# A change to a kernel

A Trainium2 kernel in raw Bass. Each change is traced through the code before it is run; then its result is given, and at the end why.

## The inputs

From the reference program:

~~~python
kernel_name = 'mk_xattn_ffn_d1_seqx_r8_15c625'
~~~

The reference program's inputs, by name, type and shape:

~~~text
x: float32 [64, 128, 128]
ctx_1024: float32 [64, 120, 128]
mask_BxS2_bf0: bool [64, 120]
L0_xattn_wq: float32 [128, 128]
L0_xattn_bq: float32 [128]
L0_xattn_wk: float32 [128, 128]
L0_xattn_bk: float32 [128]
L0_xattn_wv: float32 [128, 128]
L0_xattn_bv: float32 [128]
L0_xattn_wo: float32 [128, 128]
L0_xattn_bo: float32 [128]
L0_ffn_gate_w: float32 [128, 8]
L0_ffn_bias: float32 [8]
L0_ffn_up_w: float32 [8, 128, 512]
L0_ffn_up_b: float32 [8, 512]
L0_ffn_down_w: float32 [8, 512, 128]
L0_ffn_down_b: float32 [8, 128]
L0_ffn_sw_up: float32 [128, 512]
L0_ffn_sb_up: float32 [512]
L0_ffn_sw_down: float32 [512, 128]
L0_ffn_sb_down: float32 [128]
~~~

## The kernel

This version passes the check below. Parts that the changes do not touch are left out, as marked.

~~~python
from contextlib import ExitStack
import numpy as np
import concourse.bass as bass
from concourse import mybir
F32 = mybir.dt.float32
F32R = mybir.dt.float32r
BF16 = mybir.dt.bfloat16
U8 = mybir.dt.uint8
I32 = mybir.dt.int32
ALU = mybir.AluOpType
ACT = mybir.ActivationFunctionType
AX = mybir.AxisListType
NB, LQ, LK, D = 64, 128, 120, 128
NE, FF = 8, 512
GB = 4
NG = NB // GB
T = GB * LQ
TK = GB * LK
BIG = float(2.0 ** 100)
EPS = 1e-5
SCALE = float(1.0 / np.sqrt(8.0))
TOK = NB * LQ
NT = 2 * TOK // T + NE - 1
REGION = TOK + T
XROWS = NE * REGION + (NE - 1) * T
RW = 140
R_W, R_ID = 128, 136
WW = 2064
W_UPL, W_DNH, W_DNL, W_UPB, W_DNB, W_OH = 512, 1024, 1536, 2048, 2052, 2056
PORTIONS = ((0, 4), (4, 8), (8, 12), (12, 14), (14, 16))
PORTION_OF = [p for p, (a, z) in enumerate(PORTIONS) for _ in range(a, z)]
PB = 4 * max(z - a for a, z in PORTIONS)
EARLY = 6
TILES = ([("shared", n) for n in range(EARLY)] + [("routed", r) for r in range(NT)]
         + [("shared", n) for n in range(EARLY, NG)])
R0 = EARLY
LATE0 = EARLY + NT
NX, NP, NR, RG, NWT, NXT, NWS, NYO, NF = 5, 8, 3, 5, 4, 3, 4, 3, 3
C_ID, C_TRIL, C_CAUS, C_ONES, C_PRIO, C_MJ, C_SEL = 0, 128, 256, 384, 512, 520, 524
C_BASE, C_TAU, C_EO, C_REG, C_N = 540, 548, 588, 597, 606
RANK, SCAN = 18, 14
def constants():
    c = np.zeros((128, C_N), np.float32)
    p = np.arange(128)
    c[:, C_ID:C_ID + 128] = np.eye(128)
    c[:, C_TRIL:C_TRIL + 128] = p[:, None] <= p[None, :]
    c[:LK, C_CAUS:C_CAUS + 128] = np.where(p[:LK, None] > p[None, :], -BIG, 0.0)
    c[LK, C_CAUS:C_CAUS + 128] = 1.0
    j = np.arange(4)[:, None]
    c[:, C_ONES:C_ONES + 128] = (np.arange(32)[None, :] // 8 == j).astype(np.float32).reshape(-1)
    c[:, C_PRIO:C_PRIO + 8] = 8.0 - np.arange(8)
    c[:, C_MJ:C_MJ + 4] = (p[:, None] // 8) % 4 == np.arange(4)
    c[:, C_SEL:C_SEL + 16] = (p[:, None] % 32) // 2 == np.arange(16)
    c[:, C_BASE:C_BASE + 8] = REGION * np.arange(8) - 1
    c[:, C_TAU:C_TAU + NT] = np.arange(NT)
    c[:, C_EO:C_EO + 9] = 128 * np.minimum(np.arange(9), 7)
    c[:, C_REG:C_REG + 9] = REGION * np.arange(9)
    return c
def ids():
    p = np.arange(128, dtype=np.int32)[:, None]
    return np.concatenate([p + 128 * np.arange(NB, dtype=np.int32), TOK + 4 * p + np.arange(4, dtype=np.int32)], 1).astype(np.int32)
def stage_order():
    plan = []
    def at(slot, stage, n, i=0):
        time = 7.0 * slot if slot <= 64 else 448 + 4.0 * (slot - 64)
        plan.append((time, len(plan), stage, n, i))
# ... lines 67 to 115 left out
    for ti, (kind, n) in enumerate(TILES):
        def on(k, stage, i=0, ti=ti):
            plan.append((t0 + step * (4 * ti + k), len(plan), stage, ti, i))
# ... lines 119 to 132 left out
        if kind == "routed":
            on(8.8, "yo")
            on(8.9, "add")
        elif ti < R0:
            on(8.8, "yo")
            on(8.9, "acc_w")
        else:
            on(8.8, "finT")
# ... lines 141 to 143 left out
            if 0 <= e < EARLY:
                on(6.0, "f_load", 1)
                on(9.8, "finE")
                on(9.9, "out", 1)
    return [(s, n, i) for _, _, s, n, i in sorted(plan)]
EMPTIES = {"xT": ("xTs", 1), "k": ("k", 1), "q": ("q", 1), "V": ("V", 1), "A": ("A", 4), "nmT": ("R", 1),
           "B": ("B", 4), "PV": ("norm", 1), "wo": ("x1", 1), "x2T": ("x2Ts", 1), "router": ("router", 1),
           "rank": ("place", 1), "up": ("gelu", 1), "down": ("ye", 1), "t_xT": ("t_xs", 1), "yT": ("yo", 1), "bo": ("bo", 1), "vis": ("vis", 1)}
def bank_table(order):
    spare, table = [(i, None) for i in range(8)], {}
    freed_by = {v: k for k, (v, _) in EMPTIES.items()}
    freed_by["finT"] = "yT"
    for stage, n, i in [("vis", 0, 0), ("bo", 0, 0)] + order:
        if stage in EMPTIES and not (stage == "down" and i):
            table[stage, n, i] = [spare.pop(0) for _ in range(EMPTIES[stage][1])]
        if stage in freed_by and not (stage == "R" and i < 3):
            had = (freed_by[stage], n, 0 if stage == "R" else i)
            for g, (b, _) in enumerate(table.get(had, [])):
                spare.append((b, had + (g,)))
    return table
def xattn_moe_kernel(nc, x, ctxT, mask, maskT, wqT, wkT, wvT, woT, bqT, bkT, bvT, bo, gate_w, gbias,
                     up_w, down_w, wtail, sw_up, sb_upT, sw_down, sb_downT, consts, idc, out):
    m_dram = nc.dram_tensor("m_scratch", (NB, LK), BF16, kind="Internal").ap()
    x1_dram = nc.dram_tensor("x1_scratch", (TOK, D), F32, kind="Internal").ap()
    xs_dram = nc.dram_tensor("xs_scratch", (XROWS, RW), F32, kind="Internal").ap()
    acc_dram = nc.dram_tensor("acc_scratch", (TOK + T, D), F32, kind="Internal").ap()
    w_dram = nc.dram_tensor("w_scratch", (NE * 128, WW), F32, kind="Internal").ap()
    order = stage_order()
    bank_of = bank_table(order)
    fins = [(s, n) for s, n, _ in order if s in ("finT", "finE")]
    fin_of = {key: f for f, key in enumerate(fins)}
    def fin_group(f):
        stage, ti = fins[f]
        return TILES[ti][1] if stage == "finT" else ti - LATE0 - 2
    with ExitStack() as ctx:
        def sb(name, shape, dt=F32):
            return ctx.enter_context(nc.sbuf_tensor(name, shape, dt))
        def sem(name):
            return ctx.enter_context(nc.semaphore(name))
        def f(ap):
            return ap.bitcast(F32)
        banks = [ctx.enter_context(nc.psum_tensor(f"bank{i}", [128, 512], F32)) for i in range(8)]
        con = sb("con", [128, C_N])
# ... lines 187 to 190 left out
        idt = sb("idt", [128, NB + 4], I32)
# ... lines 192 to 204 left out
        poison = sb("poison", [128, NB])
        pz = sb("pz", [128, NB])
        pt_ = sb("pt_", [128, 2])
# ... lines 208 to 211 left out
        bqk = sb("bqk", [128, 2])
# ... lines 213 to 234 left out
        R_ = [sb(f"R{i}", [128, 4, 128], F32R) for i in range(NR)]
        rs = sb("rs", [128, 128])
        on = sb("on", [128, 128])
        oc = sb("oc", [128, 1])
        oT_ = [sb(f"oT{i}", [128, 128]) for i in range(2)]
        x2t = sb("x2t", [128, NG, T])
        er = sb("er", [128, NB, NE])
        s1 = sb("s1", [128, PB, NE])
# ... lines 243 to 246 left out
        m1 = sb("m1", [128, PB])
        m2 = sb("m2", [128, PB])
        pm = sb("pm", [128, PB])
        run = sb("run", [128, NE])
# ... lines 251 to 267 left out
        padc = sb("padc", [128, 4, RW])
        zero = x2t[:, 14, :]
# ... lines 270 to 274 left out
        ws_ = [sb(f"ws{i}", [128, 4]) for i in range(NWS)]
        ti_ = [sb(f"ti{i}", [128, 4], I32) for i in range(NWS)]
        am = sb("am", [128, 4])
        ar = sb("ar", [128, 4])
        with ExitStack() as attention:
            def asb(name, shape, dt=F32):
                return attention.enter_context(nc.sbuf_tensor(name, shape, dt))
# ... lines 282 to 288 left out
        def room(name, floats, used):
            if floats > used:
                sb(name, [128, floats - used])
# ... lines 292 to 298 left out
        yo_ = [sb(f"yo{i}", [128, 4, 128]) for i in range(NYO)]
        fa_ = [sb(f"fa{i}", [128, GB, 128]) for i in range(NF)]
        room("room_v", 2 * 16 * 160, (NYO + NF) * T)
        fx_ = [sb(f"fx{i}", [128, GB, 128]) for i in range(NF)]
        room("room_p", NP * 512, NF * T)
        xt_ = [sb(f"xt{i}", [128, 4, RW]) for i in range(NXT)]
        wt_ = [sb("wt0", [128, WW], F32R)]
# ... lines 306 to 310 left out
        d_con, d_small, d_vis, d_km8, d_km, d_mk, d_sh, d_wtl, d_z, d_trash = map(
            sem, ("d_con", "d_small", "d_vis", "d_km8", "d_km", "d_mk", "d_sh", "d_wtl", "d_z", "d_trash"))
# ... lines 313 to 315 left out
        d_stg, d_wst, d_pad, d_add = map(sem, ("d_stg", "d_wst", "d_pad", "d_add"))
        d_accw = [sem(f"d_accw{i}") for i in range(NYO)]
# ... lines 318 to 320 left out
        d_f = [sem(f"d_f{i}") for i in range(NF)]
        d_out = [sem(f"d_out{i}") for i in range(NF)]
        p_set, p_vz, p_rs1, p_rs2, p_xb, p_cut, p_wl, p_lo = map(
            sem, ("p_set", "p_vz", "p_rs1", "p_rs2", "p_xb", "p_cut", "p_wl", "p_lo"))
        v_set, v_id, v_bm, v_bob, v_km, v_vis, v_poi = map(sem, ("v_set", "v_id", "v_bm", "v_bob", "v_km", "v_vis", "v_poi"))
# ... lines 326 to 328 left out
        v_top, v_pos, v_idx, v_bar, v_tab = map(sem, ("v_top", "v_pos", "v_idx", "v_bar", "v_tab"))
        v_xl, v_id2, v_wm, v_ws, v_lo, v_ye, v_yo, v_fa, v_fin = map(
            sem, ("v_xl", "v_id2", "v_wm", "v_ws", "v_lo", "v_ye", "v_yo", "v_fa", "v_fin"))
# ... lines 332 to 337 left out
        SCATTERS = [sum(2 * 4 * (z - a) for p, (a, z) in enumerate(PORTIONS) if p % 2 == par) for par in range(2)]
        block = ctx.enter_context(nc.Block())
        @block.sync
        def _(e):
            def load_x(n):
                e.dma_start(x_[n % NX][:, :, :], x[GB * n:GB * n + GB].rearrange("b q d -> q b d")).then_inc(d_x[n % NX], 16)
            def load_ctx(n):
                e.dma_start(cx_[n % 2][:, :], ctxT[:, TK * n:TK * n + TK]).then_inc(d_cx[n % 2], 16)
# ... lines 346 to 348 left out
            for dst, src in ((wk[:, :], wkT), (wq[:, :], wqT), (wv[:, :], wvT), (wo[:, :], woT), (gw[:, :], gate_w),
                             (gb[:, :], gbias), (bv[:, :], bvT), (bob[:, :], bo.partition_broadcast(128)),
                             (bqk[:, 0:1], bqT), (bqk[:, 1:2], bkT), (idt[:, :], idc)):
                e.dma_start(dst, src).then_inc(d_small, 16)
            e.dma_start(visi[0:LK, :], maskT).then_inc(d_vis, 16)
            e.dma_start(km8[:, :], mask).then_inc(d_km8, 16)
            load_x(1)
# ... lines 356 to 360 left out
            e.dma_start(m_dram, km[:, :]).then_inc(d_km, 16)
            e.wait_ge(d_km, 16)
            e.dma_start(mrow[LK:LK + 1, :, :], m_dram.unsqueeze(0)).then_inc(d_mk, 16)
            e.wait_ge(p_set, 5)
            for n in range(EARLY, NG + 1):
                e.dma_start(acc_dram[T * n:T * n + T].rearrange("(p c) h -> p (c h)", c=4), zero).then_inc(d_z, 16)
            e.wait_ge(v_set, 1)
            for r in range(NE - 1):
                e.dma_start(xs_dram[NE * REGION + T * r:NE * REGION + T * r + T].rearrange("(p c) w -> p c w", c=4),
                            padc[:, :, :]).then_inc(d_trash, 16)
            for stage, n, i in order:
# ... lines 372 to 409 left out
                elif stage == "t_loadw":
# ... lines 411 to 419 left out
                    row = e.value_load(tab[0:1, NT + r:NT + r + 1], min_val=0, max_val=128 * (NE - 1))
                    e.dma_start(f(wt_[r % NWT][:, :]), w_dram[bass.ds(row, 128)]).then_inc(d_wt[r % NWT], 16)
                elif stage == "acc_w":
                    e.wait_ge(v_yo, n + 1)
                    e.dma_start(acc_dram[T * n:T * n + T].rearrange("(b q) d -> q b d", b=GB), yo_[n % NYO][:, :, :]).then_inc(d_accw[n % NYO], 16)
                elif stage == "f_load":
                    ff = fin_of["finE" if i else "finT", n]
                    g = fin_group(ff)
                    if ff == 0:
                        e.wait_ge(d_add, 64 * NT)
                        for q in range(NYO):
                            e.wait_ge(d_accw[q], 16 * ((EARLY - 1 - q) // NYO + 1))
                        for r in range(NX):
                            e.wait_ge(d_x1[r], 16 * ((NG - 1 - r) // NX + 1))
                    if ff >= NF:
                        e.wait_ge(d_out[ff % NF], 16 * (ff // NF))
                        e.wait_ge(v_fin, 7 * (ff - NF + 1))
                    e.dma_start(fa_[ff % NF][:, :, :], acc_dram[T * g:T * g + T].rearrange("(b q) d -> q b d", b=GB)).then_inc(d_f[ff % NF], 16)
                    e.dma_start(fx_[ff % NF][:, :, :], x1_dram[T * g:T * g + T].rearrange("(b q) d -> q b d", b=GB)).then_inc(d_f[ff % NF], 16)
                elif stage == "out":
                    ff = fin_of["finE" if i else "finT", n]
# ... lines 441 to 443 left out
            for r in range(NF):
                e.wait_ge(d_out[r], 16 * ((NG - 1 - r) // NF + 1))
            e.wait_ge(d_z, 16 * (NG + 1 - EARLY))
        @block.scalar
        def _(e):
            e.wait_ge(d_con, 16)
            e.wait_ge(v_bm, 2)
            for stage, n, i in order:
# ... lines 452 to 523 left out
                elif stage == "x2Ts":
                    bk = banks[bank_of["x2T", n, 0][0][0]]
                    e.wait_ge(m_x2T, n + 1)
                    if n == 8:
                        e.wait_ge(d_wst, 16 * NE)
                        e.wait_ge(p_wl, 2 * (NE + 1))
                    if n == 14:
                        e.wait_ge(d_z, 16 * (NG + 1 - EARLY))
                    e.activation(x2t[:, n, :], bk[:, :], ACT.Copy).then_inc(a_x2T, 1)
                elif stage == "router":
                    bk = banks[bank_of["router", n, 0][0][0]]
# ... lines 535 to 569 left out
        def _(e):
            def layer_norm_stats(n, src, stats, agg, var, s_st, s_ag, s_ve, s_rs, s_nb):
                e.wait_ge(s_nb, n)
                for b in range(GB):
                    e.bn_stats(stats[:, b, :], src[:, b, :]).then_inc(s_st, 1)
                e.wait_ge(s_st, 4 * (n + 1))
                for b in range(GB):
                    e.bn_aggr(agg[:, b, :], stats[:, b, :]).then_inc(s_ag, 1)
                e.wait_ge(s_ag, 4 * (n + 1))
                e.wait_ge(s_rs, n)
                e.tensor_scalar(var[:, :], agg[:, :, 1], EPS, None, ALU.add).then_inc(s_ve, 1)
            e.wait_ge(d_small, 176)
            e.wait_ge(p_set, 4)
            e.tensor_copy(padc[:, :, R_ID].bitcast(I32), idt[:, NB:NB + 4]).then_inc(v_set, 1)
            e.wait_ge(d_con, 16)
            e.tensor_copy(causb[:, :], con[:, C_CAUS:C_CAUS + 128]).then_inc(v_id, 1)
            e.tensor_copy(trilb[:, :], con[:, C_TRIL:C_TRIL + 128]).then_inc(v_id, 1)
            for c in range(2):
                e.tensor_scalar(bmj[:, c, :], mj, bqk[:, c:c + 1], None, ALU.mult).then_inc(v_bm, 1)
# ... lines 589 to 599 left out
            e.wait_ge(v_poi, 3)
            e.tensor_scalar(pt_[:, 0:1], pt_[:, 1:2], -1.0, 1.0, ALU.mult, ALU.add).then_inc(v_poi, 1)
            e.tensor_scalar(sc[:, :], pt_[:, 1:2], SCALE, None, ALU.mult).then_inc(v_poi, 1)
            e.tensor_scalar(poison[:, :], pz[:, :], pt_[:, 1:2], 10.0, ALU.mult, ALU.mult).then_inc(v_poi, 1)
            e.wait_ge(v_poi, 6)
            e.tensor_tensor(pz[:, :], poison[:, :], poison[:, :], ALU.subtract).then_inc(v_poi, 1)
            e.tensor_scalar(padb[0:LK, :], visu[0:LK, :], -1e30, pt_[0:LK, 1:2], ALU.mult, ALU.mult).then_inc(v_poi, 1)
            bk = banks[bank_of["bo", 0, 0][0][0]]
            e.wait_ge(m_bo, 1)
            e.tensor_tensor(bob[:, :], bk[:, 0:128], bob[:, :], ALU.add).then_inc(v_bob, 1)
            for stage, n, i in order:
# ... lines 611 to 664 left out
                elif stage == "route":
                    a, z = GB * PORTIONS[n][0], GB * PORTIONS[n][1]
                    N = z - a
                    r0 = RANK * n
                    def bc(v):
                        return v[:, 0:N].unsqueeze(2).to_broadcast([128, N, NE])
                    prio = con[:, C_PRIO:C_PRIO + 8].unsqueeze(1).to_broadcast([128, N, NE])
                    S1, S2, EQ, M = s1[:, 0:N, :], s2[:, 0:N, :], eq[:, 0:N, :], Mb[:, 0:N, :]
                    def first_of(at, src, m, hot):
                        e.wait_ge(v_top, r0 + at)
                        e.tensor_reduce(m[:, 0:N], src, AX.X, ALU.max).then_inc(v_top, 1)
                        e.wait_ge(v_top, r0 + at + 1)
                        e.tensor_tensor(EQ, src, bc(m), ALU.is_equal).then_inc(v_top, 1)
                        e.wait_ge(v_top, r0 + at + 2)
                        e.tensor_tensor(EQ, EQ, prio, ALU.mult).then_inc(v_top, 1)
                        e.wait_ge(v_top, r0 + at + 3)
                        e.tensor_reduce(pm[:, 0:N], EQ, AX.X, ALU.max).then_inc(v_top, 1)
                        e.wait_ge(v_top, r0 + at + 4)
                        e.tensor_tensor(oh[:, hot, 0:N, :], EQ, bc(pm), ALU.is_equal).then_inc(v_top, 1)
                    if i == 0:
# ... lines 685 to 690 left out
                        first_of(2, S1, m1, 0)
# ... lines 692 to 694 left out
                    elif i == 1:
                        first_of(8, S2, m2, 1)
# ... lines 697 to 699 left out
                    else:
# ... lines 701 to 710 left out
                        e.scalar_tensor_tensor(out=rows[:, 0:N, R_W:R_W + 8], in0=S1, scalar=0.1, in1=bc(m2),
                                               op0=ALU.mult, op1=ALU.mult).then_inc(v_top, 1)
                        e.tensor_copy(rows[:, 0:N, R_ID].bitcast(I32), idt[:, a:z]).then_inc(v_idx, 1)
                elif stage == "place":
                    a, z = GB * PORTIONS[n][0], GB * PORTIONS[n][1]
                    N = z - a
# ... lines 717 to 721 left out
                    e.wait_ge(p_set, 8)
# ... lines 723 to 749 left out
                elif stage == "tiles":
                    e.wait_ge(v_pos, SCAN * len(PORTIONS))
                    e.wait_ge(p_set, 11)
                    e.tensor_tensor(cnt[:, :], rowrun[0:1, :], con[0:1, C_BASE:C_BASE + 8], ALU.subtract).then_inc(v_bar, 1)
                    e.tensor_scalar(tab[:, 2 * NT:2 * NT + NE], rowrun[0:1, :], 1.0, None, ALU.add).then_inc(v_tab, 1)
                    e.wait_ge(v_bar, 1)
# ... lines 756 to 795 left out
                elif stage == "t_w":
# ... lines 797 to 800 left out
                    e.tensor_tensor(wtmp[:, :, :], xt_[r % NXT][:, :, R_W:R_W + 8],
                                    f(wt_[r % NWT][:, W_OH:W_OH + 8]).unsqueeze(1).to_broadcast([128, 4, NE]), ALU.mult).then_inc(v_wm, 1)
                    e.wait_ge(v_wm, r + 1)
                    if r >= NWS:
                        e.wait_ge(v_yo, R0 + r - NWS + 1)
                        e.wait_ge(d_add, 64 * (r - NWS + 1))
                    e.tensor_copy(ti_[r % NWS][:, :], xt_[r % NXT][:, :, R_ID].bitcast(I32)).then_inc(v_id2, 1)
                    e.tensor_reduce(ws_[r % NWS][:, :], wtmp[:, :, :], AX.X, ALU.add).then_inc(v_ws, 1)
                elif stage == "lo" and n < LATE0:
                    e.wait_ge(a_hi, k + 1)
# ... lines 811 to 823 left out
                elif stage == "yo":
# ... lines 825 to 827 left out
                    if n == 0:
                        e.wait_ge(m_PV, NB)
                    if NYO <= n < NYO + R0:
                        e.wait_ge(d_accw[n % NYO], 16 * (n // NYO))
                    elif n >= NYO:
                        e.wait_ge(d_add, 64 * (n - NYO - R0 + 1))
                    if kind == "routed":
                        e.wait_ge(v_ws, r + 1)
                        e.tensor_tensor(yo_[n % NYO][:, :, :], bk, ws_[r % NWS][:, :].unsqueeze(2).to_broadcast([128, 4, 128]), ALU.mult).then_inc(v_yo, 1)
                    else:
                        e.tensor_copy(yo_[n % NYO][:, :, :], bk).then_inc(v_yo, 1)
                elif stage in ("finT", "finE"):
                    ff = fin_of[stage, n]
                    fa, fx = fa_[ff % NF][:, :, :], fx_[ff % NF]
                    e.wait_ge(d_f[ff % NF], 32 * (ff // NF + 1))
                    if stage == "finT":
                        e.wait_ge(m_yT, n + 1)
                        bk = banks[bank_of["yT", n, 0][0][0]][:, :].rearrange("p (c h) -> p c h", c=4)
                        e.tensor_tensor(fa, bk, fa, ALU.add).then_inc(v_fa, 1)
                        e.wait_ge(v_fa, n - LATE0 + 1)
                    e.wait_ge(v_fin, 7 * ff)
                    e.tensor_reduce(am[:, :], fa, AX.X, ALU.max, apply_absolute_value=True).then_inc(v_fin, 1)
                    e.wait_ge(v_fin, 7 * ff + 1)
                    e.tensor_scalar(am[:, :], am[:, :], 1e-6, None, ALU.add).then_inc(v_fin, 1)
                    e.wait_ge(v_fin, 7 * ff + 2)
# ... lines 853 to 858 left out
        def _(e):
            e.memset(onesb[:, :], 1.0).then_inc(p_set, 1)
            e.memset(nhalf[:, :], -0.5).then_inc(p_set, 1)
            e.memset(f(onesr[:, :]), 1.0).then_inc(p_set, 1)
            e.memset(padc[:, :, :], 0.0).then_inc(p_set, 1)
            e.memset(zero, 0.0).then_inc(p_set, 1)
            e.memset(one1[:, :], 1.0).then_inc(p_set, 1)
            e.memset(sA[:, 0:16, :], 0.0).then_inc(p_set, 1)
            e.memset(sB[:, 0:16, :], 0.0).then_inc(p_set, 1)
# ... lines 868 to 875 left out
            for stage, n, i in order:
# ... lines 877 to 906 left out
                elif stage == "scatter":
                    rows, idx = x2r_[n % 2], idx_[n % 2]
                    if i == 0:
                        e.wait_ge(v_pos, SCAN * (n + 1))
                        e.wait_ge(v_top, RANK * (n + 1))
                        e.wait_ge(v_idx, n + 1)
                        e.wait_ge(a_xh2, GB * PORTIONS[n][1])
                    for c in range(2):
                        e.indirect_dma_start(xs_dram, bass.IndirectOffsetOnAxis(ap=idx[:, c, i:i + 1], axis=0), rows[:, i, :],
                                             None).then_inc(d_sc[n % 2], 16)
                elif stage == "add":
                    r = TILES[n][1]
                    e.wait_ge(v_yo, n + 1)
                    if r:
                        e.wait_ge(d_add, 64 * r)
                    else:
                        e.wait_ge(d_z, 16 * (NG + 1 - EARLY))
                        for q in range(NYO):
                            e.wait_ge(d_accw[q], 16 * ((EARLY - 1 - q) // NYO + 1))
                    for c in range(4):
                        e.indirect_dma_start(acc_dram, bass.IndirectOffsetOnAxis(ap=ti_[r % NWS][:, c:c + 1], axis=0),
                                             yo_[n % NYO][:, c, :], None, compute_op=ALU.add).then_inc(d_add, 16)
# ... lines 929 to 934 left out
        def _(e):
            def emptied(had):
                if had is None:
                    return
                stage, n, i, g = had
                t = GB * n + i
                if stage == "vis":
                    e.wait_ge(v_poi, 2)
                elif stage == "bo":
                    e.wait_ge(v_bob, 1)
                elif stage == "xT":
                    e.wait_ge(a_xT, n + 1)
                elif stage == "k":
                    e.wait_ge(a_K, 5 * (n + 1))
                elif stage == "q":
                    e.wait_ge(a_Q, 5 * (n + 1))
                elif stage == "V":
                    e.wait_ge(a_V, n + 1)
                elif stage == "A":
                    e.wait_ge(v_mx, 4 * t + g + 1)
                elif stage == "nmT":
                    e.wait_ge(v_R, 4 * (n + 1))
                elif stage == "B":
                    e.wait_ge(a_ex, 4 * t + g + 1)
                elif stage == "PV":
                    e.wait_ge(v_on, t + 1)
                elif stage == "wo":
                    e.wait_ge(v_x1, t + 1)
                elif stage == "x2T":
                    e.wait_ge(a_x2T, n + 1)
                elif stage == "router":
                    e.wait_ge(a_er, n + 1)
                elif stage == "rank":
                    e.wait_ge(v_pos, SCAN * n + 9)
                elif stage == "up":
                    e.wait_ge(a_ge, 4 * n + i + 1)
                elif stage == "down":
                    e.wait_ge(v_ye, n + 1)
                elif stage == "t_xT":
                    e.wait_ge(v_xl, n + 1)
                elif stage == "yT" and n < LATE0:
                    e.wait_ge(v_yo, n + 1)
                elif stage == "yT":
                    e.wait_ge(v_fa, n - LATE0 + 1)
            def take(stage, n, i):
                (b, had), = bank_of[stage, n, i]
                emptied(had)
                return banks[b]
# ... lines 983 to 989 left out
            e.wait_ge(d_small, 176)
            e.matmul(bk[:, 0:128], bv[:, 0:1].to_broadcast([128, 128]), wo[:, :], start=True, stop=True).then_inc(m_bo, 1)
            e.wait_ge(d_con, 16)
            for stage, n, i in order:
# ... lines 994 to 1069 left out
                elif stage == "router":
                    bk = take(stage, n, i)
                    e.wait_ge(a_x2T, n + 1)
                    e.wait_ge(p_set, 6)
# ... lines 1074 to 1078 left out
                elif stage == "rank":
                    bk = take(stage, n, i)
                    N = 8 * GB * (PORTIONS[n][1] - PORTIONS[n][0])
                    M = Mb[:, 0:N // 8, :].rearrange("p b e -> p (b e)")
# ... lines 1083 to 1126 left out
def kernel(**inputs):
    import concourse.bacc as bacc
    from concourse.bass_utils import run_bass_kernel_spmd
    def a(name):
        return np.asarray(inputs[name])
    def c(v):
        return np.ascontiguousarray(v)
    mask = c(a("mask_BxS2_bf0")).view(np.uint8)
    wtail = np.zeros((NE, 128, WW - W_UPB), np.float32)
    wtail[:, :, 0:4] = a("L0_ffn_up_b").reshape(NE, 4, 128).transpose(0, 2, 1)
    wtail[:, :, 4] = a("L0_ffn_down_b")
    wtail[:, :, W_OH - W_UPB:W_OH - W_UPB + NE] = np.eye(NE)[:, None, :]
    arrays = {
# ... lines 1140 to 1161 left out
        "idc": ids(),
# ... lines 1163 to 1165 left out
    for name, v in arrays.items():
        feeds[f"in_{name}"] = v
        args.append(nc.dram_tensor(f"in_{name}", v.shape, mybir.dt.from_np(v.dtype), kind="ExternalInput").ap())
    args.append(nc.dram_tensor("out_0", (NB, LQ, D), F32, kind="ExternalOutput").ap())
# ... lines 1170 to 1173 left out
~~~

## The check

Each version is built for the chip and then run in the instruction-level simulator with its race detector on. The run must end, and the outputs must be finite and agree with the reference within bounds. A version can fail by a data race, a semaphore race, a deadlock, NaN or inf, wrong values, a read of memory that it has not written, or a refusal by the build. The simulator fills memory that was never written with NaN and refuses most reads of bytes that still belong to an earlier tile. The race detector takes semaphore waits and drains, with what follows from them, as order. Queue order serves between TensorE's matmuls and transposes, except in the row-tile case below; on another engine it does not order a compute instruction's write after an earlier compute instruction's read, whatever the distance. It also counts as data races, when nothing orders them, two engines on one PSUM bank and 32-partition quadrant, reads included; two matmuls from different row tiles of one tiling mode into one bank and quadrant; and two Pool instructions in which different Q7 cores both read or both write the same 16 partitions, the cores being counted from each operand's start partition. A wait on an engine's compute instruction covers its earlier compute instructions. Most reads of SBUF or PSUM bytes last written under another tensor's name are refused, padding included.

## Change 1, to the kernel above

~~~diff
--- before.py
+++ after.py
@@ -24,9 +24,9 @@
 REGION = TOK + T
 XROWS = NE * REGION + (NE - 1) * T
 RW = 140
-R_W, R_ID = 128, 136
+R_W, R_F, R_ID = 128, 136, 137
 WW = 2064
-W_UPL, W_DNH, W_DNL, W_UPB, W_DNB, W_OH = 512, 1024, 1536, 2048, 2052, 2056
+W_UPL, W_DNH, W_DNL, W_UPB, W_DNB, W_F, W_OH = 512, 1024, 1536, 2048, 2052, 2053, 2056
 PORTIONS = ((0, 4), (4, 8), (8, 12), (12, 14), (14, 16))
 PORTION_OF = [p for p, (a, z) in enumerate(PORTIONS) for _ in range(a, z)]
 PB = 4 * max(z - a for a, z in PORTIONS)
@@ -37,7 +37,7 @@
 LATE0 = EARLY + NT
 NX, NP, NR, RG, NWT, NXT, NWS, NYO, NF = 5, 8, 3, 5, 4, 3, 4, 3, 3
 C_ID, C_TRIL, C_CAUS, C_ONES, C_PRIO, C_MJ, C_SEL = 0, 128, 256, 384, 512, 520, 524
-C_BASE, C_TAU, C_EO, C_REG, C_N = 540, 548, 588, 597, 606
+C_BASE, C_TAU, C_EO, C_REG, C_TOK, C_PAD, C_N = 540, 548, 588, 597, 606, 670, 674
 RANK, SCAN = 18, 14
 def constants():
     c = np.zeros((128, C_N), np.float32)
@@ -55,10 +55,9 @@
     c[:, C_TAU:C_TAU + NT] = np.arange(NT)
     c[:, C_EO:C_EO + 9] = 128 * np.minimum(np.arange(9), 7)
     c[:, C_REG:C_REG + 9] = REGION * np.arange(9)
+    c[:, C_TOK:C_TOK + NB] = p[:, None] + LQ * np.arange(NB)
+    c[:, C_PAD:C_PAD + 4] = TOK + 4 * p[:, None] + np.arange(4)
     return c
-def ids():
-    p = np.arange(128, dtype=np.int32)[:, None]
-    return np.concatenate([p + 128 * np.arange(NB, dtype=np.int32), TOK + 4 * p + np.arange(4, dtype=np.int32)], 1).astype(np.int32)
 def stage_order():
     plan = []
     def at(slot, stage, n, i=0):
@@ -132,17 +131,18 @@
         on(8.7, "yT")
         if kind == "routed":
             on(8.8, "yo")
-            on(8.9, "add")
+            on(8.9, "send")
         elif ti < R0:
             on(8.8, "yo")
-            on(8.9, "acc_w")
         else:
+            on(8.0, "fsum")
             on(8.8, "finT")
             on(8.9, "out")
             on(5.0, "f_load")
             e = ti - LATE0 - 2
             if 0 <= e < EARLY:
                 on(6.0, "f_load", 1)
+                on(9.5, "fsum", 1)
                 on(9.8, "finE")
                 on(9.9, "out", 1)
     return [(s, n, i) for _, _, s, n, i in sorted(plan)]
@@ -162,11 +162,11 @@
                 spare.append((b, had + (g,)))
     return table
 def xattn_moe_kernel(nc, x, ctxT, mask, maskT, wqT, wkT, wvT, woT, bqT, bkT, bvT, bo, gate_w, gbias,
-                     up_w, down_w, wtail, sw_up, sb_upT, sw_down, sb_downT, consts, idc, out):
+                     up_w, down_w, wtail, sw_up, sb_upT, sw_down, sb_downT, consts, out):
     m_dram = nc.dram_tensor("m_scratch", (NB, LK), BF16, kind="Internal").ap()
     x1_dram = nc.dram_tensor("x1_scratch", (TOK, D), F32, kind="Internal").ap()
     xs_dram = nc.dram_tensor("xs_scratch", (XROWS, RW), F32, kind="Internal").ap()
-    acc_dram = nc.dram_tensor("acc_scratch", (TOK + T, D), F32, kind="Internal").ap()
+    y_dram = nc.dram_tensor("y_scratch", (2 * TOK + T, D), F32, kind="Internal").ap()
     w_dram = nc.dram_tensor("w_scratch", (NE * 128, WW), F32, kind="Internal").ap()
     order = stage_order()
     bank_of = bank_table(order)
@@ -188,7 +188,6 @@
         ones32 = con[:, C_ONES:C_ONES + 128].rearrange("p (j m) -> p j m", j=4)
         mj = con[:, C_MJ:C_MJ + 4]
         sel = con[:, C_SEL:C_SEL + 16].rearrange("p (b j) -> p b j", b=4)
-        idt = sb("idt", [128, NB + 4], I32)
         trilb = sb("trilb", [128, 128], BF16)
         onesb = sb("onesb", [128, 128], BF16)
         causb = sb("causb", [128, 128], BF16)
@@ -202,7 +201,6 @@
         visi = sb("visi", [128, NB // 4], I32)
         visu = visi[:, :].bitcast(U8)
         padb = sb("padb", [128, NB])
-        poison = sb("poison", [128, NB])
         pz = sb("pz", [128, NB])
         pt_ = sb("pt_", [128, 2])
         wq = sb("wq", [128, 128])
@@ -239,6 +237,7 @@
         oT_ = [sb(f"oT{i}", [128, 128]) for i in range(2)]
         x2t = sb("x2t", [128, NG, T])
         er = sb("er", [128, NB, NE])
+        poison = er[:, 0:8, :].rearrange("p b e -> p (b e)")
         s1 = sb("s1", [128, PB, NE])
         s2 = sb("s2", [128, PB, NE])
         eq = sb("eq", [128, PB, NE])
@@ -247,6 +246,7 @@
         m1 = sb("m1", [128, PB])
         m2 = sb("m2", [128, PB])
         pm = sb("pm", [128, PB])
+        pm1 = sb("pm1", [128, PB])
         run = sb("run", [128, NE])
         rowrun = sb("rowrun", [128, NE])
         sA = sb("sA", [128, 16 + PB, NE])
@@ -266,7 +266,6 @@
         rowf = sb("rowf", [1, NT])
         tab = sb("tab", [1, 2 * NT + NE], I32)
         padc = sb("padc", [128, 4, RW])
-        zero = x2t[:, 14, :]
         wsh = sb("wsh", [128, W_UPB], F32R)
         shb = sb("shb", [128, 8])
         stg_ = [x2t[:, 12, :], x2t[:, 13, :]]
@@ -274,6 +273,7 @@
         wtmp = sb("wtmp", [128, 4, NE])
         ws_ = [sb(f"ws{i}", [128, 4]) for i in range(NWS)]
         ti_ = [sb(f"ti{i}", [128, 4], I32) for i in range(NWS)]
+        second = sb("second", [128, 4])
         am = sb("am", [128, 4])
         ar = sb("ar", [128, 4])
         with ExitStack() as attention:
@@ -298,9 +298,11 @@
         gl_ = [sb(f"gl{i}", [128, T], F32R) for i in range(RG)]
         yo_ = [sb(f"yo{i}", [128, 4, 128]) for i in range(NYO)]
         fa_ = [sb(f"fa{i}", [128, GB, 128]) for i in range(NF)]
-        room("room_v", 2 * 16 * 160, (NYO + NF) * T)
+        es_ = [sb(f"es{i}", [128, GB, 128]) for i in range(4)]
         fx_ = [sb(f"fx{i}", [128, GB, 128]) for i in range(NF)]
-        room("room_p", NP * 512, NF * T)
+        fb_ = [sb(f"fb{i}", [128, GB, 128]) for i in range(NF)]
+        es_ += [sb(f"es{i}", [128, GB, 128]) for i in range(4, EARLY)]
+        room("room_p", NP * 512, (2 * NF + EARLY - 4) * T)
         xt_ = [sb(f"xt{i}", [128, 4, RW]) for i in range(NXT)]
         wt_ = [sb("wt0", [128, WW], F32R)]
         room("room_m", NB * LK // 2, NXT * 4 * RW + WW)
@@ -308,20 +310,20 @@
             wt_.append(sb(f"wt{1 + i}", [128, WW], F32R))
             room(f"room_r{i}", PB * RW, WW)
         wt_.append(sb("wt3", [128, WW], F32R))
-        d_con, d_small, d_vis, d_km8, d_km, d_mk, d_sh, d_wtl, d_z, d_trash = map(
-            sem, ("d_con", "d_small", "d_vis", "d_km8", "d_km", "d_mk", "d_sh", "d_wtl", "d_z", "d_trash"))
+        d_con, d_small, d_vis, d_km8, d_km, d_mk, d_sh, d_wtl, d_trash = map(
+            sem, ("d_con", "d_small", "d_vis", "d_km8", "d_km", "d_mk", "d_sh", "d_wtl", "d_trash"))
         d_x = [sem(f"d_x{i}") for i in range(NX)]
         d_cx = [sem(f"d_cx{i}") for i in range(2)]
         d_x1 = [sem(f"d_x1_{i}") for i in range(NX)]
-        d_stg, d_wst, d_pad, d_add = map(sem, ("d_stg", "d_wst", "d_pad", "d_add"))
-        d_accw = [sem(f"d_accw{i}") for i in range(NYO)]
+        d_stg, d_wst, d_pad = map(sem, ("d_stg", "d_wst", "d_pad"))
+        d_y = [sem(f"d_y{i}") for i in range(NYO)]
         d_sc = [sem(f"d_sc{i}") for i in range(2)]
         d_t = [sem(f"d_t{i}") for i in range(NXT)]
         d_wt = [sem(f"d_wt{i}") for i in range(NWT)]
         d_f = [sem(f"d_f{i}") for i in range(NF)]
         d_out = [sem(f"d_out{i}") for i in range(NF)]
-        p_set, p_vz, p_rs1, p_rs2, p_xb, p_cut, p_wl, p_lo = map(
-            sem, ("p_set", "p_vz", "p_rs1", "p_rs2", "p_xb", "p_cut", "p_wl", "p_lo"))
+        p_set, p_vz, p_rs1, p_rs2, p_xb, p_cut, p_wl, p_lo, p_fs = map(
+            sem, ("p_set", "p_vz", "p_rs1", "p_rs2", "p_xb", "p_cut", "p_wl", "p_lo", "p_fs"))
         v_set, v_id, v_bm, v_bob, v_km, v_vis, v_poi = map(sem, ("v_set", "v_id", "v_bm", "v_bob", "v_km", "v_vis", "v_poi"))
         v_st1, v_ag1, v_ve1, v_nb1, v_st2, v_ag2, v_ve2, v_nb2 = map(
             sem, ("v_st1", "v_ag1", "v_ve1", "v_nb1", "v_st2", "v_ag2", "v_ve2", "v_nb2"))
@@ -348,7 +350,7 @@
             load_ctx(0)
             for dst, src in ((wk[:, :], wkT), (wq[:, :], wqT), (wv[:, :], wvT), (wo[:, :], woT), (gw[:, :], gate_w),
                              (gb[:, :], gbias), (bv[:, :], bvT), (bob[:, :], bo.partition_broadcast(128)),
-                             (bqk[:, 0:1], bqT), (bqk[:, 1:2], bkT), (idt[:, :], idc)):
+                             (bqk[:, 0:1], bqT), (bqk[:, 1:2], bkT)):
                 e.dma_start(dst, src).then_inc(d_small, 16)
             e.dma_start(visi[0:LK, :], maskT).then_inc(d_vis, 16)
             e.dma_start(km8[:, :], mask).then_inc(d_km8, 16)
@@ -361,9 +363,6 @@
             e.dma_start(m_dram, km[:, :]).then_inc(d_km, 16)
             e.wait_ge(d_km, 16)
             e.dma_start(mrow[LK:LK + 1, :, :], m_dram.unsqueeze(0)).then_inc(d_mk, 16)
-            e.wait_ge(p_set, 5)
-            for n in range(EARLY, NG + 1):
-                e.dma_start(acc_dram[T * n:T * n + T].rearrange("(p c) h -> p (c h)", c=4), zero).then_inc(d_z, 16)
             e.wait_ge(v_set, 1)
             for r in range(NE - 1):
                 e.dma_start(xs_dram[NE * REGION + T * r:NE * REGION + T * r + T].rearrange("(p c) w -> p c w", c=4),
@@ -419,22 +418,20 @@
                         e.wait_ge(v_ye, n - NWT + 1)
                     row = e.value_load(tab[0:1, NT + r:NT + r + 1], min_val=0, max_val=128 * (NE - 1))
                     e.dma_start(f(wt_[r % NWT][:, :]), w_dram[bass.ds(row, 128)]).then_inc(d_wt[r % NWT], 16)
-                elif stage == "acc_w":
-                    e.wait_ge(v_yo, n + 1)
-                    e.dma_start(acc_dram[T * n:T * n + T].rearrange("(b q) d -> q b d", b=GB), yo_[n % NYO][:, :, :]).then_inc(d_accw[n % NYO], 16)
                 elif stage == "f_load":
                     ff = fin_of["finE" if i else "finT", n]
                     g = fin_group(ff)
                     if ff == 0:
-                        e.wait_ge(d_add, 64 * NT)
                         for q in range(NYO):
-                            e.wait_ge(d_accw[q], 16 * ((EARLY - 1 - q) // NYO + 1))
+                            e.wait_ge(d_y[q], 64 * ((NT - 1 - q) // NYO + 1))
                         for r in range(NX):
                             e.wait_ge(d_x1[r], 16 * ((NG - 1 - r) // NX + 1))
                     if ff >= NF:
                         e.wait_ge(d_out[ff % NF], 16 * (ff // NF))
                         e.wait_ge(v_fin, 7 * (ff - NF + 1))
-                    e.dma_start(fa_[ff % NF][:, :, :], acc_dram[T * g:T * g + T].rearrange("(b q) d -> q b d", b=GB)).then_inc(d_f[ff % NF], 16)
+                    for c, dst in enumerate((fa_, fb_)):
+                        e.dma_start(dst[ff % NF][:, :, :], y_dram[TOK * c + T * g:TOK * c + T * g + T]
+                                    .rearrange("(b q) d -> q b d", b=GB)).then_inc(d_f[ff % NF], 16)
                     e.dma_start(fx_[ff % NF][:, :, :], x1_dram[T * g:T * g + T].rearrange("(b q) d -> q b d", b=GB)).then_inc(d_f[ff % NF], 16)
                 elif stage == "out":
                     ff = fin_of["finE" if i else "finT", n]
@@ -443,7 +440,6 @@
                     e.dma_start(out[GB * g:GB * g + GB].rearrange("b q d -> q b d"), fx_[ff % NF][:, :, :]).then_inc(d_out[ff % NF], 16)
             for r in range(NF):
                 e.wait_ge(d_out[r], 16 * ((NG - 1 - r) // NF + 1))
-            e.wait_ge(d_z, 16 * (NG + 1 - EARLY))
         @block.scalar
         def _(e):
             e.wait_ge(d_con, 16)
@@ -527,8 +523,6 @@
                     if n == 8:
                         e.wait_ge(d_wst, 16 * NE)
                         e.wait_ge(p_wl, 2 * (NE + 1))
-                    if n == 14:
-                        e.wait_ge(d_z, 16 * (NG + 1 - EARLY))
                     e.activation(x2t[:, n, :], bk[:, :], ACT.Copy).then_inc(a_x2T, 1)
                 elif stage == "router":
                     bk = banks[bank_of["router", n, 0][0][0]]
@@ -578,10 +572,10 @@
                 e.wait_ge(s_ag, 4 * (n + 1))
                 e.wait_ge(s_rs, n)
                 e.tensor_scalar(var[:, :], agg[:, :, 1], EPS, None, ALU.add).then_inc(s_ve, 1)
-            e.wait_ge(d_small, 176)
-            e.wait_ge(p_set, 4)
-            e.tensor_copy(padc[:, :, R_ID].bitcast(I32), idt[:, NB:NB + 4]).then_inc(v_set, 1)
+            e.wait_ge(d_small, 160)
+            e.wait_ge(p_set, 5)
             e.wait_ge(d_con, 16)
+            e.tensor_copy(padc[:, :, R_ID], con[:, C_PAD:C_PAD + 4]).then_inc(v_set, 1)
             e.tensor_copy(causb[:, :], con[:, C_CAUS:C_CAUS + 128]).then_inc(v_id, 1)
             e.tensor_copy(trilb[:, :], con[:, C_TRIL:C_TRIL + 128]).then_inc(v_id, 1)
             for c in range(2):
@@ -600,9 +594,9 @@
             e.wait_ge(v_poi, 3)
             e.tensor_scalar(pt_[:, 0:1], pt_[:, 1:2], -1.0, 1.0, ALU.mult, ALU.add).then_inc(v_poi, 1)
             e.tensor_scalar(sc[:, :], pt_[:, 1:2], SCALE, None, ALU.mult).then_inc(v_poi, 1)
-            e.tensor_scalar(poison[:, :], pz[:, :], pt_[:, 1:2], 10.0, ALU.mult, ALU.mult).then_inc(v_poi, 1)
+            e.tensor_scalar(poison, pz[:, :], pt_[:, 1:2], 10.0, ALU.mult, ALU.mult).then_inc(v_poi, 1)
             e.wait_ge(v_poi, 6)
-            e.tensor_tensor(pz[:, :], poison[:, :], poison[:, :], ALU.subtract).then_inc(v_poi, 1)
+            e.tensor_tensor(pz[:, :], poison, poison, ALU.subtract).then_inc(v_poi, 1)
             e.tensor_scalar(padb[0:LK, :], visu[0:LK, :], -1e30, pt_[0:LK, 1:2], ALU.mult, ALU.mult).then_inc(v_poi, 1)
             bk = banks[bank_of["bo", 0, 0][0][0]]
             e.wait_ge(m_bo, 1)
@@ -670,7 +664,7 @@
                         return v[:, 0:N].unsqueeze(2).to_broadcast([128, N, NE])
                     prio = con[:, C_PRIO:C_PRIO + 8].unsqueeze(1).to_broadcast([128, N, NE])
                     S1, S2, EQ, M = s1[:, 0:N, :], s2[:, 0:N, :], eq[:, 0:N, :], Mb[:, 0:N, :]
-                    def first_of(at, src, m, hot):
+                    def first_of(at, src, m, pm, hot):
                         e.wait_ge(v_top, r0 + at)
                         e.tensor_reduce(m[:, 0:N], src, AX.X, ALU.max).then_inc(v_top, 1)
                         e.wait_ge(v_top, r0 + at + 1)
@@ -688,12 +682,12 @@
                         e.wait_ge(v_top, r0 + 1)
                         e.reciprocal(S1, S2).then_inc(v_top, 1)
                         e.wait_ge(v_pos, SCAN * n)
-                        first_of(2, S1, m1, 0)
+                        first_of(2, S1, m1, pm1, 0)
                         e.wait_ge(v_top, r0 + 7)
                         e.scalar_tensor_tensor(out=S2, in0=oh[:, 0, 0:N, :], scalar=-4.0, in1=S1, op0=ALU.mult,
                                                op1=ALU.add).then_inc(v_top, 1)
                     elif i == 1:
-                        first_of(8, S2, m2, 1)
+                        first_of(8, S2, m2, pm, 1)
                         e.wait_ge(v_top, r0 + 13)
                         e.wait_ge(m_rk, n)
                         e.tensor_tensor(M, oh[:, 0, 0:N, :], oh[:, 1, 0:N, :], ALU.add).then_inc(v_top, 1)
@@ -710,7 +704,8 @@
                         rows = x2r_[n % 2]
                         e.scalar_tensor_tensor(out=rows[:, 0:N, R_W:R_W + 8], in0=S1, scalar=0.1, in1=bc(m2),
                                                op0=ALU.mult, op1=ALU.mult).then_inc(v_top, 1)
-                        e.tensor_copy(rows[:, 0:N, R_ID].bitcast(I32), idt[:, a:z]).then_inc(v_idx, 1)
+                        e.tensor_copy(rows[:, 0:N, R_F], pm1[:, 0:N]).then_inc(v_idx, 1)
+                        e.tensor_copy(rows[:, 0:N, R_ID], con[:, C_TOK + a:C_TOK + z]).then_inc(v_idx, 1)
                 elif stage == "place":
                     a, z = GB * PORTIONS[n][0], GB * PORTIONS[n][1]
                     N = z - a
@@ -800,11 +795,13 @@
                     e.wait_ge(v_ws, r)
                     e.tensor_tensor(wtmp[:, :, :], xt_[r % NXT][:, :, R_W:R_W + 8],
                                     f(wt_[r % NWT][:, W_OH:W_OH + 8]).unsqueeze(1).to_broadcast([128, 4, NE]), ALU.mult).then_inc(v_wm, 1)
-                    e.wait_ge(v_wm, r + 1)
+                    e.tensor_scalar(second[:, :], xt_[r % NXT][:, :, R_F], f(wt_[r % NWT][:, W_F:W_F + 1]), float(TOK),
+                                    ALU.not_equal, ALU.mult).then_inc(v_wm, 1)
+                    e.wait_ge(v_wm, 2 * (r + 1))
                     if r >= NWS:
                         e.wait_ge(v_yo, R0 + r - NWS + 1)
-                        e.wait_ge(d_add, 64 * (r - NWS + 1))
-                    e.tensor_copy(ti_[r % NWS][:, :], xt_[r % NXT][:, :, R_ID].bitcast(I32)).then_inc(v_id2, 1)
+                        e.wait_ge(d_y[(r - NWS) % NYO], 64 * ((r - NWS) // NYO + 1))
+                    e.tensor_tensor(ti_[r % NWS][:, :], xt_[r % NXT][:, :, R_ID], second[:, :], ALU.add).then_inc(v_id2, 1)
                     e.tensor_reduce(ws_[r % NWS][:, :], wtmp[:, :, :], AX.X, ALU.add).then_inc(v_ws, 1)
                 elif stage == "lo" and n < LATE0:
                     e.wait_ge(a_hi, k + 1)
@@ -827,26 +824,27 @@
                     e.wait_ge(m_yT, n + 1)
                     if n == 0:
                         e.wait_ge(m_PV, NB)
-                    if NYO <= n < NYO + R0:
-                        e.wait_ge(d_accw[n % NYO], 16 * (n // NYO))
-                    elif n >= NYO:
-                        e.wait_ge(d_add, 64 * (n - NYO - R0 + 1))
                     if kind == "routed":
+                        if r >= NYO:
+                            e.wait_ge(d_y[r % NYO], 64 * (r // NYO))
                         e.wait_ge(v_ws, r + 1)
-                        e.tensor_tensor(yo_[n % NYO][:, :, :], bk, ws_[r % NWS][:, :].unsqueeze(2).to_broadcast([128, 4, 128]), ALU.mult).then_inc(v_yo, 1)
+                        e.tensor_tensor(yo_[r % NYO][:, :, :], bk, ws_[r % NWS][:, :].unsqueeze(2).to_broadcast([128, 4, 128]), ALU.mult).then_inc(v_yo, 1)
                     else:
-                        e.tensor_copy(yo_[n % NYO][:, :, :], bk).then_inc(v_yo, 1)
+                        e.tensor_copy(es_[r][:, :, :], bk).then_inc(v_yo, 1)
                 elif stage in ("finT", "finE"):
                     ff = fin_of[stage, n]
-                    fa, fx = fa_[ff % NF][:, :, :], fx_[ff % NF]
-                    e.wait_ge(d_f[ff % NF], 32 * (ff // NF + 1))
+                    fa, fx = fa_[ff % NF], fx_[ff % NF]
+                    e.wait_ge(p_fs, ff + 1)
+                    e.wait_ge(d_f[ff % NF], 48 * (ff // NF + 1))
                     if stage == "finT":
                         e.wait_ge(m_yT, n + 1)
-                        bk = banks[bank_of["yT", n, 0][0][0]][:, :].rearrange("p (c h) -> p c h", c=4)
-                        e.tensor_tensor(fa, bk, fa, ALU.add).then_inc(v_fa, 1)
-                        e.wait_ge(v_fa, n - LATE0 + 1)
+                        own = banks[bank_of["yT", n, 0][0][0]][:, :].rearrange("p (c h) -> p c h", c=4)
+                    else:
+                        own = es_[fin_group(ff)][:, :, :]
+                    e.tensor_tensor(fa[:, :, :], own, fa[:, :, :], ALU.add).then_inc(v_fa, 1)
+                    e.wait_ge(v_fa, ff + 1)
                     e.wait_ge(v_fin, 7 * ff)
-                    e.tensor_reduce(am[:, :], fa, AX.X, ALU.max, apply_absolute_value=True).then_inc(v_fin, 1)
+                    e.tensor_reduce(am[:, :], fa[:, :, :], AX.X, ALU.max, apply_absolute_value=True).then_inc(v_fin, 1)
                     e.wait_ge(v_fin, 7 * ff + 1)
                     e.tensor_scalar(am[:, :], am[:, :], 1e-6, None, ALU.add).then_inc(v_fin, 1)
                     e.wait_ge(v_fin, 7 * ff + 2)
@@ -861,7 +859,8 @@
             e.memset(nhalf[:, :], -0.5).then_inc(p_set, 1)
             e.memset(f(onesr[:, :]), 1.0).then_inc(p_set, 1)
             e.memset(padc[:, :, :], 0.0).then_inc(p_set, 1)
-            e.memset(zero, 0.0).then_inc(p_set, 1)
+            e.wait_ge(p_set, 4)
+            e.memset(padc[:, :, R_F:R_F + 1], -1.0).then_inc(p_set, 1)
             e.memset(one1[:, :], 1.0).then_inc(p_set, 1)
             e.memset(sA[:, 0:16, :], 0.0).then_inc(p_set, 1)
             e.memset(sB[:, 0:16, :], 0.0).then_inc(p_set, 1)
@@ -909,23 +908,22 @@
                     if i == 0:
                         e.wait_ge(v_pos, SCAN * (n + 1))
                         e.wait_ge(v_top, RANK * (n + 1))
-                        e.wait_ge(v_idx, n + 1)
+                        e.wait_ge(v_idx, 2 * (n + 1))
                         e.wait_ge(a_xh2, GB * PORTIONS[n][1])
                     for c in range(2):
                         e.indirect_dma_start(xs_dram, bass.IndirectOffsetOnAxis(ap=idx[:, c, i:i + 1], axis=0), rows[:, i, :],
                                              None).then_inc(d_sc[n % 2], 16)
-                elif stage == "add":
+                elif stage == "send":
                     r = TILES[n][1]
                     e.wait_ge(v_yo, n + 1)
-                    if r:
-                        e.wait_ge(d_add, 64 * r)
-                    else:
-                        e.wait_ge(d_z, 16 * (NG + 1 - EARLY))
-                        for q in range(NYO):
-                            e.wait_ge(d_accw[q], 16 * ((EARLY - 1 - q) // NYO + 1))
+                    e.wait_ge(v_id2, r + 1)
                     for c in range(4):
-                        e.indirect_dma_start(acc_dram, bass.IndirectOffsetOnAxis(ap=ti_[r % NWS][:, c:c + 1], axis=0),
-                                             yo_[n % NYO][:, c, :], None, compute_op=ALU.add).then_inc(d_add, 16)
+                        e.indirect_dma_start(y_dram, bass.IndirectOffsetOnAxis(ap=ti_[r % NWS][:, c:c + 1], axis=0),
+                                             yo_[r % NYO][:, c, :], None).then_inc(d_y[r % NYO], 16)
+                elif stage == "fsum":
+                    ff = fin_of["finE" if i else "finT", n]
+                    e.wait_ge(d_f[ff % NF], 48 * (ff // NF + 1))
+                    e.tensor_tensor(fa_[ff % NF][:, :, :], fa_[ff % NF][:, :, :], fb_[ff % NF][:, :, :], ALU.add).then_inc(p_fs, 1)
                 elif stage == "lo" and n >= LATE0:
                     e.wait_ge(a_hi, k + 1)
                     if k >= RG:
@@ -975,7 +973,7 @@
                 elif stage == "yT" and n < LATE0:
                     e.wait_ge(v_yo, n + 1)
                 elif stage == "yT":
-                    e.wait_ge(v_fa, n - LATE0 + 1)
+                    e.wait_ge(v_fa, fin_of["finT", n] + 1)
             def take(stage, n, i):
                 (b, had), = bank_of[stage, n, i]
                 emptied(had)
@@ -987,7 +985,7 @@
             e.matmul(bk[:, 0:64], trilb[0:LK, :], vis[0:LK, :], start=True, stop=True)
             e.matmul(bk[:, 64:128], onesb[0:LK, :], vis[0:LK, :], start=True, stop=True, skip_group_check=True).then_inc(m_vis, 1)
             bk = take("bo", 0, 0)
-            e.wait_ge(d_small, 176)
+            e.wait_ge(d_small, 160)
             e.matmul(bk[:, 0:128], bv[:, 0:1].to_broadcast([128, 128]), wo[:, :], start=True, stop=True).then_inc(m_bo, 1)
             e.wait_ge(d_con, 16)
             for stage, n, i in order:
@@ -1135,6 +1133,7 @@
     wtail = np.zeros((NE, 128, WW - W_UPB), np.float32)
     wtail[:, :, 0:4] = a("L0_ffn_up_b").reshape(NE, 4, 128).transpose(0, 2, 1)
     wtail[:, :, 4] = a("L0_ffn_down_b")
+    wtail[:, :, W_F - W_UPB] = 8.0 - np.arange(NE)[:, None]
     wtail[:, :, W_OH - W_UPB:W_OH - W_UPB + NE] = np.eye(NE)[:, None, :]
     arrays = {
         "x": c(a("x")),
@@ -1159,7 +1158,6 @@
         "sw_down": c(a("L0_ffn_sw_down").reshape(4, 128, D).transpose(1, 0, 2).reshape(128, FF)),
         "sb_downT": c(a("L0_ffn_sb_down").reshape(128, 1)),
         "consts": constants(),
-        "idc": ids(),
     }
     nc = bacc.Bacc("TRN2", target_bir_lowering=False, num_devices=1)
     feeds, args = {}, []
~~~

### Trace

1. Hunks in order.
- Constants: `R_F=136`, `R_ID=137`, `W_F=2053`, `C_TOK`, `C_PAD`, `C_N=674`; `ids()` goes.
- Stage order: `add` becomes `send`; `acc_w` goes; `fsum` is added.
- DRAM: `acc_dram` becomes `y_dram` with 2*TOK+T rows.
- SBUF: `idt`, `poison` and `zero` go, with `poison` now a view of `er`; `pm1`, `second`, `es_` and `fb_` come.
- Semaphores: `d_z`, `d_add`, `d_accw` go; `d_y[3]` and `p_fs` come; `d_small` counts 160.
- Sync: no zero fill, no `acc_w`; `f_load` makes three loads. ScalarE drops its `d_z` wait.
- VectorE: float ids, `pm1`, `second`, new `yo` targets, new `fin` sums. GpSimd: `R_F` memset, `send`, `fsum`. PE: `v_fa` count and `d_small`. Host: `W_F` tail column.

2. Set-up counts. The small loads are wk, wq, wv, wo, gw, gb, bv, bob and two into bqk: ten, so 160 agrees. The new memset takes the fifth `p_set` place that the memset of `zero` had, so later thresholds 6, 8 and 11 keep their meaning. It overlaps the padc memset, and `e.wait_ge(p_set, 4)` stands between them. VectorE waits `p_set, 5` and `d_con, 16` before writing `padc[:, :, R_ID]`. Other `d_small` uses may sit in omitted lines.

3. Does `poison` in `er` collide with router output? `er[:, 0:8, :]` is 64 columns, the right shape. VectorE writes it and reads it after `v_poi, 6`. ScalarE writes `er` after router matmuls; PE waits `a_x2T`, which follows the attention output `v_x1` on VectorE. A wait on a VectorE instruction covers its earlier ones, so the set-up reads are covered. Omitted uses of `poison` cannot be judged.

4. Overlay space. The first area is 5120 floats: yo, fa and four es make 10*512 = 5120. The second is 8*512 = 4096: fx, fb and two es make 8*512, and `room_p` adds nothing. The first `es_` write is `yo` at n=0, after `m_PV, NB`, when all PV matmuls are done. So `es_[0..5]` is written once each, for shared n = 0..5, over finished attention data.

5. First/second choice. `pm1` becomes the maximum of hot*prio, which is 8-e for the first expert; `W_F` holds 8-e. Equal gives 0, unequal gives TOK. `pm1` is rewritten by the next portion after `v_pos, SCAN*n`, a VectorE count later than the copy into `rows`. `second` is rewritten at r+1 after `e.wait_ge(v_ws, r)` with its own r, and that increment follows the `ti_` add. The two `v_wm` increments per tile match `2*(r+1)`. Floats up to 16895 convert exactly to I32. The two `v_idx` increments match `2*(n+1)`.

6. `yo_` slots and `d_y`. Tile r=0 takes slot 0 unwaited; r=3 waits `d_y[0] >= 64`; r=20 waits `d_y[2] >= 384`, six earlier uses (2,5,...,17); r=38 waits `d_y[2] >= 768`, twelve uses. A slot's next four sends cannot start before that wait, since `send` waits `v_yo`. Every wait is therefore at a full count, with no foreign increment able to meet it. `ti_` slot r%4 waits for tile r-4's sends: r=4 waits `d_y[0] >= 64`. `f_load` at ff=0 waits 64*13 on each of three, and 39 tiles make 13 per slot.

7. `fsum`. `f_load` makes 3*16 = 48 per use. GpSimd adds two SBUF tensors, legal there. Orders by time offset: T at 8.0, E at 9.5, next T at 12.0; `finT` 8.8, `finE` 9.8: the same ff order. Slot reuse waits `v_fin` of ff-3, which follows `p_fs` and so the `fb` read. Deadlock question: last `send` is at 4*44+8.9 = 184.9, first `f_load` at 185.0, first `fsum` at 188. Load ff=4 at 197 needs ff=1, finished at 192.8; ff=6 at 201 needs ff=3 at 197.8. No cycle appears. `v_fa` now counts ff, and PE uses `fin_of["finT", n] + 1`.

8. Removed order: the old `add` had `e.wait_ge(d_add, 64 * r)`. The new `send` has only `v_yo` and `v_id2`. Real rows: each token goes once to id and once to TOK+id, so these are disjoint across tiles. Pad rows: `padc` holds id TOK+4p+c and `R_F` = -1, never equal to 8-e, so the index is 2*TOK+4p+c, within the tensor. Every one of the NE-1 = 7 trash tiles stored by sync carries these same 512 ids, and pads behind each expert's rows presumably come from `padc` too (those lines are omitted).

9. Can two unordered sends hit those rows? Routed rows total 16384 = 32*512, and 39 tiles are always run, so 3584 pad rows are sent. With typical counts the last expert's partial tile is followed by one or more trash tiles (the mapping is in omitted lines). Take r=37 and r=38, both trash. `yo` for 38 waits `d_y[2]`, tile 35's sends; `ti_` for 38 waits tile 34's. Nothing waits for tile 37's or 36's DMA before 38's is issued. Both write `y_dram` rows 16384 to 16895.

10. Does the GpSimd queue order them? The Trainium skill, on DMA bandwidth and descriptors, says DMAs on the same engine or queue are not ordered in their writes and only the completion semaphore orders them. So these are two unordered writes to the same DRAM bytes. The data is never read (`f_load` stops at 2*TOK), so values are unaffected. Within one tile the four columns are distinct modulo 4.

11. Does the detector compare rows of indirect destinations? The passing `scatter` issues two unordered indirect DMAs into `xs_dram`, so a whole-tensor comparison is not made; either exact rows are used or such writes go unchecked. The printed lines do not decide which.

12. Weighing: the counts, slots, overlays and values close. The one fault found is the write-after-write on the pad rows of `y_dram` between neighbouring sends, which nothing orders since the `d_add` wait went. The forecast is a data race, with doubt about whether indirect rows are compared.

Verdict before the run: it fails with a data race (chance of passing: 45 in 100).

### Result

The version failed with a data race.

~~~text
RaceCondition: Single-core race (core 0)
WRITE(y_scratch) without proper synchronization with prior op WRITE(y_scratch) that updates d_y0 to 720, but this WRITE only waited on d_y0 >= 704. Both are SDMA packets (numbered per (queue, engine) ring, over the whole run, in the order their producers registered them): prior is packet #260 on SWDGE queue 0 (qPoolDynamic) engine 4; current is packet #264 on SWDGE queue 0 (qPoolDynamic) engine 0: different SDMA engines of one queue, and nothing but a waited semaphore orders packets across engines. Remedy: wait the earlier DMA's semaphore before issuing the later one, or keep every packet of o [cut]
Prior Instruction I-10759 :  PL DMACopy out=[dt.float32@y_scratch_set:[[128, 16896], [1, 128]]] in=[dt.float32@yo0_set:[[512, 128], [1, 128]], dt.int32@ti1_set:[[4, 128], [1, 1]], R[Pool_last_index_10757]] queue=qPoolDynamic mode=Copy oob_is_err=True cce_op=AluOpType.bypass single_packet=False ant_dge_precooked=False  update:S[d_y0]+=16
Current Instruction I-10773 :  PL DMACopy out=[dt.float32@y_scratch_set:[[128, 16896], [1, 128]]] in=[dt.float32@yo1_set:[[512, 128], [1, 128]], dt.int32@ti2_set:[[4, 128], [1, 1]], R[Pool_last_index_10771]] queue=qPoolDynamic mode=Copy oob_is_err=True cce_op=AluOpType.bypass single_packet=False ant_dge_precooked=False  update:S[d_y1]+=16
~~~

## Trying a fix

Steps 9 and 10 found it. The prior write is tile 33 (`yo0`, `ti1`, 720 = 64*11 + 16), the current one tile 34 (`yo1`, `ti2`); the waited 704 is tile 30's total. Each `send` must wait for its predecessor's full count, which also orders pads further apart.

~~~diff
--- before.py
+++ after.py
@@ -918,4 +918,6 @@
                     e.wait_ge(v_yo, n + 1)
                     e.wait_ge(v_id2, r + 1)
+                    if r:
+                        e.wait_ge(d_y[(r - 1) % NYO], 64 * ((r - 1) // NYO + 1))
                     for c in range(4):
                         e.indirect_dma_start(y_dram, bass.IndirectOffsetOnAxis(ap=ti_[r % NWS][:, c:c + 1], axis=0),
~~~

Tile 34 now waits `d_y[0] >= 768`, all of tile 33's sends, and so on back to tile 0. The next increments on the awaited semaphore come from tile r + 2, later in the same queue, so the count is exact. No cycle arises, and no space is added. The late `fsum`, `finT` and `finE` stages are the main remaining risk, since the run may have stopped before them; their printed counts close. Chance of passing: 88 in 100.

The patched version passed the check.

The run confirms that the wait closes the race and that the late `fsum`, `finT` and `finE` stages pass; it was not run on a chip. It cures the fault but adds more order than needed: real rows of neighbouring tiles are distinct, yet their sends no longer overlap. "Each `send` must wait" is therefore too strong, since separate pad rows for sends that may overlap would also do. The printed lines show no other place to mend.

## Why change 1 failed

The rule that decides the case is that only a waited semaphore orders packets across engines; it comes from the message and from the Trainium skill's page on DMA. Before the change, `e.wait_ge(d_add, 64 * r)` ordered consecutive tiles, so shared pad destinations were harmless. The message names no rows; that the shared ones are pad rows follows from the code, since each real row is written once.

On a chip the values would likely be unharmed (not run): `f_load` reads only rows below 2*TOK, so whichever pad write lands last is never read.

The trace in hindsight. The forecast was right, and by the real cause. Steps 8 to 10 decided it and hold.

The pair 37 and 38 in step 9 was an example; the run stopped at an earlier pair. Step 9's "typical counts" and the pads behind each expert's rows in step 8 rested on omitted lines. Step 11's doubt is settled: the failing run shows that indirect destinations are compared, and the patched version still issues the four columns of a tile with no wait between them and passes, so the rows actually addressed count. That also settles the odds, left at 45 for this doubt.

To carry over. When accumulating scatters chained by a semaphore become plain scatters without the chain, check every destination index across all tiles whose scatters nothing orders, padding rows included, even if nobody reads those rows.
